# A change to a kernel

A Trainium2 kernel in raw Bass. Each change is traced through the code before it is run; then its result is given, and at the end why.

## The inputs

From the reference program:

~~~python
kernel_name = 'mk_macaron_d1_jaxref_r4_5df440'
~~~

The reference program's inputs, by name, type and shape:

~~~text
L0_attn_x: float32 [1, 4096, 256]
L0_attn_wq: float32 [256, 256]
L0_attn_bq: float32 [256]
L0_attn_wk: float32 [256, 256]
L0_attn_bk: float32 [256]
L0_attn_wv: float32 [256, 256]
L0_attn_bv: float32 [256]
L0_attn_wo: float32 [256, 256]
L0_attn_bo: float32 [256]
L0_ffn_wqkv: float32 [2, 256, 1536]
L0_ffn_q_scale: float32 [2, 64]
L0_ffn_k_scale: float32 [2, 64]
L0_ffn_wo: float32 [2, 512, 256]
L0_ffn_ln_g: float32 [2, 256]
L0_ffn_ln_b: float32 [2, 256]
L0_ffn_w1: float32 [2, 256, 1364]
L0_ffn_b1: float32 [2, 1364]
L0_ffn_w2: float32 [2, 682, 256]
L0_ffn_b2: float32 [2, 256]
~~~

## The kernel

This version passes the check below. Parts that the changes do not touch are left out, as marked.

~~~python
from collections import namedtuple
from contextlib import ExitStack
import numpy as np
import concourse.bass as bass
from concourse import mybir
F32 = mybir.dt.float32
BF16 = mybir.dt.bfloat16
ALU = mybir.AluOpType
ACT = mybir.ActivationFunctionType
AX = mybir.AxisListType
P = 128
D = 256
KC = D // P
S = 4096
NT = S // P
DEPTH = 2
WH = 8
WD = 64
INNER = WH * WD
HID = int(D * 4 * 2 / 3)
NC = -(-HID // P)
NH = 16
HD = D // NH
GT = 4
NG = NT // GT
# ... lines 26 to 32 stand in the diff
    return Tile(2 * p + slot, 2 * (p + before) + slot, slot, p + before)
def exists(pair, odd, ahead):
    return not isinstance(pair, int) or 0 <= 2 * pair + odd + ahead < NT
def pass_gate(eng, sem, semaphore, value):
    eng.wait_ge(semaphore, value)
    eng.sem_inc(sem.gates_passed, 1)
def stepped(eng, step, first, last):
    for s in range(first, 2):
        step(s // 2, s % 2)
    with eng.Fori(1, NT // 2 - 1) as pair:
        for odd in range(2):
            step(pair, odd)
    for s in range(NT - 2, last + 1):
        step(s // 2, s % 2)
def window_attention(nc, m, sem, before):
    with ExitStack() as ctx:
        def sb(name, shape, dt=F32):
            return ctx.enter_context(nc.sbuf_tensor(name + m.tag, shape, dt))
        def ps(name, shape, dt=F32):
            return ctx.enter_context(nc.psum_tensor(name + m.tag, shape, dt))
        X, h = m.X, sb("h", [P, 2, D])
        hT = sb("hT", [P, 2, KC, P])
        rope_raw = sb("rope_raw", [P, 2, 4, WD])
        rope = sb("rope", [P, 2, 4, WD])
        squares = sb("squares", [P, 2, INNER])
        ssq = sb("ssq", [P, 2, 2 * WH])
        rnorm = sb("rnorm", [P, 2, 2 * WH])
# ... lines 60 to 66 stand in the diff
        smax = sb("smax", [P, 2, WH])
        nbias = sb("nbias", [P, 2, WH])
        probs = sb("probs", [P, 2, WH, 2 * P])
# ... lines 70 to 84 stand in the diff
            nc.sync.dma_start(m.wqkv[:], m.wqkv_dram[m.layer]).then_inc(sem.w_attn_in, 16)
            nc.sync.dma_start(m.scales[:], m.scales_dram[m.layer].partition_broadcast(P)).then_inc(sem.w_attn_in, 16)
            nc.sync.dma_start(m.wo[:], m.wo_dram[m.layer]).then_inc(sem.w_attn_in, 16)
            def load(pair, odd):
                a = tile_at(pair, before, odd)
                if exists(pair, odd, -2):
                    sp.wait_ge(sem.hT_made, a.count - 1)
                    sp.wait_ge(sem.rope_made, a.count - 1)
                nc.sync.dma_start(h[:, a.slot, 0:P], X[:, a.place, 0:P]).then_inc(sem.h_in[a.slot], 16)
                nc.sync.dma_start(h[1:P, a.slot, P:D], X[0:P - 1, a.place, P:D]).then_inc(sem.h_in[a.slot], 16)
                last = m.zeros[0:1, 0:P] if not exists(pair, odd, -1) else X[P - 1:P, a.place - 1, P:D]
                nc.sync.dma_start(h[0:1, a.slot, P:D], last).then_inc(sem.h_in[a.slot], 16)
                nc.sync.dma_start(rope_raw[:, a.slot], m.rope_dram[a.place]).then_inc(sem.rope_in[a.slot], 16)
            for s in range(2):
                load(s // 2, s % 2)
            with sp.Fori(1, NT // 2) as pair:
                for odd in range(2):
                    load(pair, odd)
            for dst, src in m.mlp_weights(m.layer):
                nc.sync.dma_start(dst, src).then_inc(sem.w_mlp_in, 16)
        @block.tensor
        def _(pe):
            def step(pair, odd):
                cur, nxt, nxt2, prv = (tile_at(pair, before, odd, k) for k in (0, 1, 2, -1))
                is_cur, is_nxt, is_nxt2, is_prv = (exists(pair, odd, k) for k in (0, 1, 2, -1))
                is_prv2 = exists(pair, odd, -2)
                if is_cur:
                    pe.wait_ge(sem.qk_rotated, cur.count + 1)
                    for c, slot in ((0, QT), (1, KT)):
                        if is_prv:
                            pe.wait_ge(sem.masked, WH * prv.count + 4 + 2 * c)
                        for j in range(WH // 2):
                            mm = nc.tensor.transpose(ring[:, slot, j * P:(j + 1) * P], qk[:, c, j * P:(j + 1) * P], m.ident[:])
                        mm.then_inc(sem.qkT_made, 1)
                if is_nxt2:
                    pe.wait_ge(sem.h_in[nxt2.slot], 48 * nxt2.turn + 48)
                    if is_prv:
                        pe.wait_ge(sem.masked, WH * prv.count + 8)
                    elif is_nxt:
                        pe.wait_ge(sem.hT_copied, nxt.count + 1)
                    for c in range(KC):
# ... lines 126 to 188 stand in the diff
                    for c in range(KC):
# ... lines 190 to 200 stand in the diff
            def step(pair, odd):
                cur, nxt, nxt2, prv = (tile_at(pair, before, odd, k) for k in (0, 1, 2, -1))
# ... lines 203 to 230 stand in the diff
        @block.vector
        def _(dve):
            def step(pair, odd):
                cur, nxt, nxt2, prv = (tile_at(pair, before, odd, k) for k in (0, 1, 2, -1))
# ... lines 235 to 272 stand in the diff
                    H = WD // 2
                    nc.vector.tensor_tensor(cr[:, :, :, 0:H], raw[:, :, :, H:WD],
# ... lines 275 to 284 stand in the diff
            def scale_tables(pair, odd, ahead):
                a = tile_at(pair, before, odd, ahead)
                pool.wait_ge(sem.rope_in[a.slot], 16 * a.turn + 16)
                if exists(pair, odd, ahead - 2):
# ... lines 289 to 316 stand in the diff
        def sb(name, shape, dt=F32):
            return ctx.enter_context(nc.sbuf_tensor(name + m.tag, shape, dt))
        def ps(name, shape, dt=F32):
            return ctx.enter_context(nc.psum_tensor(name + m.tag, shape, dt))
        X, h = m.X, sb("mh", [P, GT, D])
        stats = sb("stats", [P, GT, nc.vector.BN_STATS_DIM])
        mv = sb("mv", [P, GT, 2])
        shifted_var = sb("shifted_var", [P, GT])
        rstd = sb("rstd", [P, GT])
        hn = sb("hn", [P, GT, D])
        hT = sb("mhT", [P, KC, GW])
        gate = sb("gate", [P, 2, GW])
        u = sb("u", [P, NC, GW])
        xb = sb("xb", [P, GT, D])
        turn_ps = ps("turn_ps", [P, 2, 4, P])
        ag_ps = ps("ag_ps", [P, 2, 2, GW])
        y_ps = ps("y_ps", [P, 2, 512])
        block = ctx.enter_context(nc.Block())
        def groups(eng, body):
            with eng.Fori(0, NG - 1) as g:
                body(g, before + g, True)
            body(NG - 1, before + NG - 1, False)
        @block.sync
        def _(sp):
            def load(g, count, first):
                if not first:
                    sp.wait_ge(sem.ln_applied, GT * count)
                nc.sync.dma_start(h[:, :, 0:P], X[:, bass.ds(g * GT, GT), 0:P]).then_inc(sem.mh_in, 16)
                nc.sync.dma_start(h[1:P, :, P:D], X[0:P - 1, bass.ds(g * GT, GT), P:D]).then_inc(sem.mh_in, 16)
                before_group = m.zeros[0:1, 0:P] if first else X[P - 1:P, g * GT - 1, P:D]
                nc.sync.dma_start(h[0:1, 0, P:D], before_group).then_inc(sem.mh_in, 16)
                nc.sync.dma_start(h[0:1, 1:GT, P:D], X[P - 1:P, bass.ds(g * GT, GT - 1), P:D]).then_inc(sem.mh_in, 16)
            load(0, before, True)
            with sp.Fori(1, NG) as g:
                load(g, before + g, False)
        @block.tensor
        def _(pe):
            def turn(count):
                for t in range(GT):
# ... lines 356 to 358 left out
                    for c in range(KC):
                        mm = nc.tensor.transpose(turn_ps[:, t % 2, c], hn[:, t, c * P:(c + 1) * P], m.ident[:])
                    mm.then_inc(sem.mhT_made, 1)
            pe.wait_ge(sem.w_mlp_in, m.w_mlp_count(before))
            turn(before)
            def body(g, count, more):
                pe.wait_ge(sem.mhT_copied, GT * count + GT)
                for c, w in enumerate(widths):
                    if c >= 2:
                        pe.wait_ge(sem.u_made, NC * count + c - 1)
                    for half in range(2):
                        for k in range(KC):
                            mm = nc.tensor.matmul(ag_ps[0:w, c % 2, half], m.w1[:, k, half * HID + c * P:half * HID + c * P + w],
                                                  hT[:, k], start=(k == 0), stop=(k == KC - 1))
# ... lines 373 to 375 left out
                for t in range(GT):
# ... lines 377 to 380 left out
                    for c, w in enumerate(widths):
# ... lines 382 to 386 left out
        def _(act):
            act.wait_ge(sem.w_mlp_in, m.w_mlp_count(before))
            def body(g, count, more):
                for c, w in enumerate(widths):
# ... lines 391 to 396 left out
        def _(dve):
            def layernorm(count):
# ... lines 399 to 401 left out
                for t in range(GT):
                    pass_gate(dve, sem, sem.stats_made, GT * count + t + 1)
                    nc.vector.bn_aggr(mv[:, t], stats[:, t]).then_inc(sem.mv_made, 1)
                dve.wait_ge(sem.rstd_made, count + 1)
                for t in range(GT):
                    nc.vector.tensor_scalar(hn[:, t], h[:, t], mv[:, t, 0:1], rstd[:, t:t + 1], ALU.subtract, ALU.mult).then_inc(sem.ln_applied, 1)
            def hidden(c, w, count):
                dve.wait_ge(sem.gelu_made, NC * count + c + 1)
                nc.vector.scalar_tensor_tensor(out=u[0:w, c], in0=ag_ps[0:w, c % 2, 0], scalar=m.b1[0:w, 0, c:c + 1],
                                               in1=gate[0:w, c % 2], op0=ALU.add, op1=ALU.mult).then_inc(sem.u_made, 1)
            def copy_turned(t, count):
                dve.wait_ge(sem.mhT_made, GT * count + t + 1)
                for k in range(KC):
                    mm = nc.vector.tensor_scalar(hT[:, k, t * P:(t + 1) * P], turn_ps[:, t % 2, k],
                                                 m.ln[:, 0, k:k + 1], m.ln[:, 1, k:k + 1], ALU.mult, ALU.add)
                mm.then_inc(sem.mhT_copied, 1)
            dve.wait_ge(sem.w_mlp_in, m.w_mlp_count(before))
            layernorm(before)
            for t in range(GT):
                copy_turned(t, before)
            def body(g, count, more):
                for c, w in enumerate(widths):
                    if c == 2 and more:
                        layernorm(count + 1)
                    if c == 0 and not isinstance(count, int) or c == 0 and count > before:
# ... lines 427 to 431 left out
                for t in range(GT):
# ... lines 433 to 435 left out
                    nc.vector.tensor_tensor(X[:, g * GT + t], xb[:, t], y_ps[:, t % 2, 0:D], ALU.add).then_inc(sem.mx_added, 1)
            groups(dve, body)
        @block.gpsimd
        def _(pool):
            def rstds(count):
                pass_gate(pool, sem, sem.mv_made, GT * count + GT)
                nc.gpsimd.tensor_scalar(shifted_var[:], mv[:, :, 1], EPS, None, ALU.add).then_inc(sem.eps_added, 1)
                pool.wait_ge(sem.eps_added, count + 1)
                nc.gpsimd.tensor_tensor(rstd[:], shifted_var[:], m.minus_half[:, 0:GT], ALU.pow).then_inc(sem.rstd_made, 1)
            pool.wait_ge(sem.w_mlp_in, m.w_mlp_count(before))
            rstds(before)
            def body(g, count, more):
                if not isinstance(count, int) or count > before:
                    pool.wait_ge(sem.mx_added, GT * count)
                nc.gpsimd.tensor_tensor(xb[:], X[:, bass.ds(g * GT, GT)], m.b2[:].unsqueeze(1).broadcast_to([P, GT, D]), ALU.add).then_inc(sem.xb_made, 1)
# ... lines 451 to 455 left out
def rejoin(nc, m, sem, base, scale, store, normalise):
    X = m.X
    with ExitStack() as ctx:
        def sb(name, shape, dt=F32):
            return ctx.enter_context(nc.sbuf_tensor(name + m.tag, shape, dt))
# ... lines 461 to 467 left out
        joined, stats_made, mv_made, eps_added, rstd_made = (
            ctx.enter_context(nc.semaphore(n + m.tag)) for n in ("joined", "jstats_made", "jmv_made", "jeps", "jrstd_made"))
# ... lines 470 to 473 left out
        def _(sp):
            for q in range(NQ if base is not None else 0):
                if scale is None:
                    nc.sync.dma_start(X[:, q * CT:(q + 1) * CT], chunk(base, q)).then_inc(base_in[q], 16)
# ... lines 478 to 482 left out
        def _(act):
            if store is not None:
                for q in range(NQ):
                    act.wait_ge(joined, q + 1)
                    nc.scalar.dma_start(chunk(store, q), X[:, q * CT:(q + 1) * CT]).then_inc(stored[q], 16)
# ... lines 488 to 490 left out
        def _(dve):
            if scale is not None:
                for q in range(NQ):
                    dve.wait_ge(base_in[q], 16)
                    x = X[:, q * CT:(q + 1) * CT].rearrange("p t d -> p (t d)")
                    nc.vector.scalar_tensor_tensor(out=x, in0=x, scalar=scale, in1=part[:, q % 2].rearrange("p t d -> p (t d)"),
                                                   op0=ALU.mult, op1=ALU.add).then_inc(joined, 1)
            if normalise:
                for q in range(NQ):
# ... lines 500 to 505 left out
                    for t in range(CT):
                        nc.vector.bn_stats(stats[:, t], X[:, q * CT + t]).then_inc(stats_made, 1)
# ... lines 508 to 515 left out
        def _(pool):
            if normalise:
                for q in range(NQ):
                    pool.wait_ge(mv_made, CT * (q + 1))
                    nc.gpsimd.tensor_scalar(shifted_var[:], mv[:, :, 1], EPS, None, ALU.add).then_inc(eps_added, 1)
                    pool.wait_ge(eps_added, q + 1)
                    nc.gpsimd.tensor_tensor(rstd[:], shifted_var[:], m.minus_half[:, 0:CT], ALU.pow).then_inc(rstd_made, 1)
def project_heads(nc, m, sem):
    X = m.X
    with ExitStack() as ctx:
        def sb(name, shape, dt=F32):
            return ctx.enter_context(nc.sbuf_tensor(name, shape, dt))
        def ps(name, shape, dt=F32):
            return ctx.enter_context(nc.psum_tensor(name, shape, dt))
# ... lines 530 to 538 left out
        tab = sb("c_tab", [P, 2, 2, 2, HD])
# ... lines 540 to 553 left out
        def _(sp):
            nc.sync.dma_start(w[:], m.cwqkv_dram).then_inc(w_in, 16)
            nc.sync.dma_start(bias[:], m.cbias_dram.partition_broadcast(P)).then_inc(w_in, 16)
            def load(pair, odd):
# ... lines 558 to 562 left out
                nc.sync.dma_start(x[:, a.slot], X[:, a.place]).then_inc(tile_in[a.slot], 16)
                nc.sync.dma_start(tab[:, a.slot], m.crope_dram[a.place]).then_inc(tile_in[a.slot], 16)
# ... lines 565 to 580 left out
        def _(pe):
            def step(pair, odd):
# ... lines 583 to 615 left out
        def _(act):
            def step(pair, odd):
                if exists(pair, odd, 1):
                    a = tile_at(pair, 0, odd, 1)
                    act.wait_ge(xT_made, a.count + 1)
                    nc.scalar.copy(xT[:, a.slot], xT_ps[:, 0:D].rearrange("p (c t) -> p c t", t=P)).then_inc(xT_copied, 1)
                if exists(pair, odd, -1):
# ... lines 623 to 626 left out
                    nc.scalar.copy(parts[:, a.slot, :, 0], rot[:, a.slot]).then_inc(high_made, 1)
                    act.wait_ge(rest_made, a.count + 1)
                    nc.scalar.copy(parts[:, a.slot, :, 1], rest[:, a.slot]).then_inc(mid_made, 1)
                if exists(pair, odd, -2):
# ... lines 631 to 633 left out
                    for qk in range(2):
                        act.wait_ge(partsT_made, 2 * a.count + 1 + qk)
                        nc.scalar.copy(partsT[:, a.slot, 6 * qk:6 * qk + 6], partsT_ps[:, qk, 0:6]).then_inc(partsT_copied, 1)
            stepped(act, step, -1, NT + 1)
        @block.vector
        def _(dve):
            dve.wait_ge(w_in, 32)
            def step(pair, odd):
                if exists(pair, odd, 0):
# ... lines 643 to 646 left out
                    nc.vector.tensor_tensor(qkb[:, a.slot].rearrange("p c n -> p (c n)"), qk_ps[:], bias[:, 0:2 * D], ALU.add).then_inc(qk_biased, 1)
                    pass_gate(dve, sem, v_summed, a.count + 1)
                    nc.vector.tensor_tensor(m.V[:, a.place, :, 0:HD], v_ps[:, 0:D].rearrange("p (h d) -> p h d", d=HD),
                                            bias[:, 2 * D:3 * D].rearrange("p (h d) -> p h d", d=HD), ALU.add).then_inc(v_biased, 1)
# ... lines 651 to 654 left out
                    nc.vector.tensor_tensor(turned[:, a.slot].rearrange("p c (h d) -> p c h d", d=HD),
                                            qkb[:, a.slot].rearrange("p c (h d) -> p c h d", d=HD),
                                            tab[:, a.slot, :, 0].unsqueeze(2).broadcast_to([P, 2, NH, HD]), ALU.mult).then_inc(turned_made, 1)
# ... lines 658 to 665 left out
        def _(pool):
            nc.gpsimd.memset(m.V[:, :, :, HD:HD + 1], 1.0)
            def step(pair, odd):
# ... lines 669 to 687 left out
                nc.gpsimd.tensor_tensor(rot[:, a.slot], turned[:, a.slot], crossed[:, a.slot], ALU.add).then_inc(rot_made, 1)
# ... lines 689 to 718 left out
def causal_attention(nc, m, sem):
    with ExitStack() as ctx:
        def sb(name, shape, dt=F32):
            return ctx.enter_context(nc.sbuf_tensor(name, shape, dt))
        def ps(name, shape, dt=F32):
            return ctx.enter_context(nc.psum_tensor(name, shape, dt))
# ... lines 725 to 730 left out
        probs = sb("d_probs", [P, 4, 2, GW])
# ... lines 732 to 741 left out
        o_ps = ps("d_o", [P, 2, 512])
# ... lines 743 to 772 left out
        def _(pe):
            def chunk(h, b, i, slot):
# ... lines 775 to 778 left out
                last = c == t // GT
# ... lines 780 to 800 left out
            def scores(h, b, n):
# ... lines 802 to 837 left out
            def body(h, b, more):
                for quad in range(NQUAD):
# ... lines 840 to 843 left out
                    for j in range(2):
                        if quad + 1 < NQUAD:
                            scores(h, b, 2 * quad + 2 + j)
                        elif more:
                            scores(h + 1, 1 - b, j)
# ... lines 849 to 854 left out
        def _(act):
            act.sem_inc(exp_made, FREE_ST)
            act.sem_inc(o_read, FREE_O)
            def copy_sums(h, g):
                quad = (g + 1) * (g + 2) // 2 - 1
                act.wait_ge(pv_done, FREE_PROBS + len(PAIRS) * h + 2 * quad + 2)
                nc.scalar.copy(sums[:, g % 2], o_ps[:, g % 2]).then_inc(o_read, 1)
            def body(h, b, more):
                for n, (g, j0) in enumerate(PAIRS):
# ... lines 864 to 866 left out
                    nc.scalar.activation(probs[:, n % 4, :, col:GW], st[:, n % 2, :, col:GW], ACT.Exp).then_inc(exp_made, 1)
# ... lines 868 to 872 left out
        def _(dve):
            def split_maxima(h):
                nc.vector.tensor_reduce(neg_max[:], chunk_max[:], AX.X, ALU.max, negate=True).then_inc(max_made, 1)
# ... lines 876 to 883 left out
            def item(h, b, which, more):
                n, slot = item_count(h, which, more), item_slot(h, b, which, more)
                kind, i = which
                if kind == "chunk":
# ... lines 888 to 890 left out
                    nc.vector.tensor_reduce(chunk_max[:, t, c:c + 1], s_ps[:, slot, 0:w], AX.X, ALU.max).then_inc(s_read, 1)
# ... lines 892 to 901 left out
                else:
                    pass_gate(dve, sem, s_made, n + 1)
                    nc.vector.tensor_reduce(m.O[:, GT * i:GT * (i + 1), h],
                                            s_ps[:, slot].rearrange("p (t c d) -> p t d c", t=GT, c=4)[:, :, 0:HD + 1],
                                            AX.X, ALU.add).then_inc(s_read, 1)
# ... lines 907 to 917 left out
        def _(pool):
# ... lines 919 to 921 left out
            def body(h, b, more):
                if more:
                    pass_gate(pool, sem, pv_done, FREE_PROBS + len(PAIRS) * h)
                    nc.gpsimd.tensor_copy(vh[:, 1 - b, :, 0:HD + 1], m.V[:, :, h + 1]).then_inc(v_in, 1)
            heads(pool, body)
def project_out(nc, m, sem):
    X = m.X
    with ExitStack() as ctx:
        def sb(name, shape, dt=F32):
            return ctx.enter_context(nc.sbuf_tensor(name, shape, dt))
        def ps(name, shape, dt=F32):
            return ctx.enter_context(nc.psum_tensor(name, shape, dt))
        names = "e_w_in recip_made o_made oT_made oT_copied y_made base_made joined".split()
        w_in, recip_made, o_made, oT_made, oT_copied, y_made, base_made, joined = (ctx.enter_context(nc.semaphore("e_" + n)) for n in names)
# ... lines 936 to 940 left out
        oT = sb("e_oT", [P, 2, KC, P])
# ... lines 942 to 944 left out
        oT_ps = ps("e_oT_ps", [P, 2, 512])
        y_ps = ps("e_y_ps", [P, 2, 512])
        block = ctx.enter_context(nc.Block())
        @block.sync
        def _(sp):
            nc.sync.dma_start(w[:], m.cwo_dram).then_inc(w_in, 16)
            nc.sync.dma_start(bias[:], m.cbo_dram.partition_broadcast(P)).then_inc(w_in, 16)
            def load(pair, odd):
                a = tile_at(pair, 0, odd)
                if exists(pair, odd, -2):
                    sp.wait_ge(base_made, a.count - 1)
                nc.sync.dma_start(mid[:, a.slot], m.mid_dram[bass.ts(a.place, P)]).then_inc(mid_in[a.slot], 16)
# ... lines 957 to 962 left out
        def _(pe):
            def step(pair, odd):
                if exists(pair, odd, 0):
                    a = tile_at(pair, 0, odd)
                    pe.wait_ge(o_made, a.count + 1)
                    if exists(pair, odd, -2):
                        pe.wait_ge(oT_copied, a.count - 1)
                    for c in range(KC):
                        mm = nc.tensor.transpose(oT_ps[:, a.slot, c * P:(c + 1) * P], o[:, a.slot, c * P:(c + 1) * P], m.ident[:])
                    mm.then_inc(oT_made, 1)
                if exists(pair, odd, -1):
                    a = tile_at(pair, 0, odd, -1)
                    pe.wait_ge(oT_copied, a.count + 1)
# ... lines 976 to 979 left out
                    for c in range(KC):
                        mm = nc.tensor.matmul(y_ps[:, a.slot, 0:D], oT[:, a.slot, c], w[:, c], start=(c == 0), stop=(c == KC - 1))
                    mm.then_inc(y_made, 1)
            stepped(pe, step, 0, NT)
        @block.scalar
        def _(act):
            def step(pair, odd):
                if exists(pair, odd, 0):
                    a = tile_at(pair, 0, odd)
                    act.wait_ge(oT_made, a.count + 1)
                    if exists(pair, odd, -2):
                        act.wait_ge(y_made, a.count - 1)
                    nc.scalar.copy(oT[:, a.slot], oT_ps[:, a.slot, 0:D].rearrange("p (c t) -> p c t", t=P)).then_inc(oT_copied, 1)
                if exists(pair, odd, -1):
                    a = tile_at(pair, 0, odd, -1)
                    act.wait_ge(joined, a.count + 1)
                    nc.scalar.dma_start(m.late_dram[bass.ts(a.place, P)], late[:, a.slot]).then_inc(late_out[a.slot], 16)
            stepped(act, step, 0, NT)
# ... lines 998 to 1000 left out
        def _(dve):
            def step(pair, odd):
                if exists(pair, odd, 0):
                    a = tile_at(pair, 0, odd)
                    nc.vector.reciprocal(recip[:, a.slot], m.O[:, a.place, :, HD]).then_inc(recip_made, 1)
                    pass_gate(dve, sem, recip_made, a.count + 1)
                    if exists(pair, odd, -2):
                        pass_gate(dve, sem, oT_made, a.count - 1)
                    nc.vector.tensor_tensor(o[:, a.slot].rearrange("p (h d) -> p h d", d=HD), m.O[:, a.place, :, 0:HD],
                                            recip[:, a.slot].unsqueeze(2).broadcast_to([P, NH, HD]), ALU.mult).then_inc(o_made, 1)
                if exists(pair, odd, -1):
                    a = tile_at(pair, 0, odd, -1)
                    dve.wait_ge(base_made, a.count + 1)
                    if exists(pair, odd, -3):
                        dve.wait_ge(late_out[a.slot], 16 * a.turn)
                    dve.wait_ge(y_made, a.count + 1)
                    nc.vector.tensor_tensor(late[:, a.slot], base[:, a.slot], y_ps[:, a.slot, 0:D], ALU.add).then_inc(joined, 1)
                    pass_gate(dve, sem, joined, a.count + 1)
                    nc.vector.tensor_copy(X[:, a.place], late[:, a.slot])
            stepped(dve, step, 0, NT)
        @block.gpsimd
        def _(pool):
            pool.wait_ge(w_in, 32)
            def step(pair, odd):
                if exists(pair, odd, 0):
                    a = tile_at(pair, 0, odd)
                    pool.wait_ge(mid_in[a.slot], 16 * a.turn + 16)
                    if exists(pair, odd, -2):
                        pool.wait_ge(joined, a.count - 1)
# ... lines 1030 to 1036 stand in the diff
class Memory:
    pass
def window_masks():
    i, j = np.arange(P)[:, None], np.arange(P)[None, :]
    own = np.where(j > i, NEG, 0.0)
    past = np.where(j < i, NEG, 0.0)
    even, odd = np.concatenate([own, past], 1), np.concatenate([past, own], 1)
    first = np.concatenate([own, np.full((P, P), NEG)], 1)
    return np.stack([even, odd, first], 1).astype(np.float32)
def window_tables():
    half = np.arange(0, WD, 2, dtype=np.float32)
    inv = (np.float32(1.0) / np.float32(10000.0) ** (half / np.float32(WD))).astype(np.float32)
    t = np.arange(S, dtype=np.float32)
    freqs = t[:, None] * inv[None, :]
    base = (half + np.float32(0.4 * WD)) / np.float32(1.4 * WD)
    power = (t - np.float32(S // 2)) / np.float32(P // 2)
    scale = base[None, :].astype(np.float64) ** power[:, None].astype(np.float64)
    two = lambda a: np.concatenate([a, a], -1)
    cos, sin = two(np.cos(freqs.astype(np.float64))), np.sin(freqs.astype(np.float64))
    sin = np.concatenate([-sin, sin], -1)
    scale = two(scale)
    tables = np.stack([8.0 * cos * scale, 8.0 * sin * scale, cos / scale, sin / scale], 1)
    return np.ascontiguousarray(tables.reshape(NT, P, 4, WD).astype(np.float32))
def build(nc, a, out, stage=99):
    with ExitStack() as ctx:
        m, made = Memory(), {}
        def sb(name, shape, dt=F32):
            return ctx.enter_context(nc.sbuf_tensor(name, shape, dt))
# ... lines 1065 to 1068 left out
        sem = namedtuple("Semaphores", made)(**made)
        m.X = sb("X", [P, NT, D])
        m.ident = sb("ident", [P, P])
# ... lines 1072 to 1076 left out
        m.minus_half = sb("minus_half", [P, 2 * WH])
        m.wqkv = sb("wqkv", [P, KC, 3 * INNER])
        m.wo = sb("wo", [P, INNER // P, D])
        m.scales = sb("scales", [P, 4, WD])
# ... lines 1081 to 1085 left out
        m.wqkv_dram = a["wqkv"].rearrange("l (c p) n -> l p c n", p=P)
        m.wo_dram = a["wo"].rearrange("l (c p) n -> l p c n", p=P)
        m.scales_dram = a["scales"]
        m.rope_dram = a["rope"]
# ... lines 1090 to 1106 left out
        m.half = lambda h, b: (h - b) // 2
        m.w_mlp_count = lambda before: before * (16 * 6 // NG) + 96
        m.w_attn_count = lambda before: before * (48 // (NT // 2)) + 48
        with nc.Block() as block:
            @block.sync
            def _(sp):
                nc.sync.dma_start(m.ident[:], a["ident"]).then_inc(sem.consts_in, 16)
# ... lines 1114 to 1118 left out
            def _(pool):
                nc.gpsimd.memset(m.zeros[:], 0.0)
                nc.gpsimd.memset(m.minus_half[:], -0.5)
# ... lines 1122 to 1155 left out
def arrays(i):
    f = lambda n: np.ascontiguousarray(i["L0_" + n])
    swap = lambda s: np.concatenate([s[:, WD // 2:], s[:, :WD // 2]], 1)
# ... lines 1159 to 1163 left out
    return {
        "x": f("attn_x").reshape(S, D),
        "wqkv": f("ffn_wqkv"), "wo": f("ffn_wo"), "scales": np.ascontiguousarray(np.stack([qs, swap(qs), ks, swap(ks)], 1)),
# ... lines 1167 to 1170 left out
        "rope": window_tables(), "masks": window_masks(), "ident": np.eye(P, dtype=np.float32),
# ... lines 1172 to 1183 left out
~~~

## The check

Each version is built for the chip and then run in the instruction-level simulator with its race detector on. The run must end, and the outputs must be finite and agree with the reference within bounds. A version can fail by a data race, a semaphore race, a deadlock, NaN or inf, wrong values, a read of memory that it has not written, or a refusal by the build. The simulator fills memory that was never written with NaN and refuses most reads of bytes that still belong to an earlier tile.

## Change 1, to the kernel above

~~~diff
--- before.py
+++ after.py
@@ -26,7 +26,6 @@
 GW = GT * P
 NEG = -1e30
 EPS = 1e-5
-HEAD_ORDER = [0, 2, 1, 3, 4, 6, 5, 7]
 Tile = namedtuple("Tile", "place count slot turn")
 def tile_at(pair, before, odd, ahead=0):
     p, slot = pair + (odd + ahead) // 2, (odd + ahead) % 2
@@ -60,7 +59,7 @@
         turned = sb("turned", [P, 2, INNER])
         crossed = sb("crossed", [P, 2, INNER])
         qk = sb("qk", [P, 2, INNER])
-        qT = sb("qT", [P, WH // 2, P])
+        qT = sb("qT", [P, WH // 2, 2, P])
         kT = sb("kT", [P, WH // 2, 2, P])
         v = sb("v", [P, 2, INNER])
         scores = sb("scores", [P, WH, 2 * P])
@@ -70,15 +69,14 @@
         psum_row = sb("psum_row", [P, 2, WH])
         rsum = sb("rsum", [P, 2, WH])
         probsT = sb("probsT", [P, WH, 2, P])
-        o = sb("o", [P, INNER])
         oT = sb("oT", [P, INNER // P, P])
         qkv_ps = ps("qkv_ps", [P, 3, INNER])
-        out_ps = ps("out_ps", [P, INNER])
+        o_ps = ps("o_ps", [P, INNER // P, P])
         ring = ps("ring", [P, 4, INNER])
         QT, KT, HT = 0, 1, 2
         PT = [3, 0, 1, 2]
         SC = [3, 0, 1, 2]
-        OS = 3
+        OUT = 3
         block = ctx.enter_context(nc.Block())
         @block.sync
         def _(sp):
@@ -126,63 +124,60 @@
                         mm = nc.tensor.transpose(ring[:, HT, c * P:(c + 1) * P], h[:, nxt2.slot, c * P:(c + 1) * P], m.ident[:])
                     mm.then_inc(sem.hT_made, 1)
                 if is_prv:
-                    for n in range(4):
-                        pe.wait_ge(sem.probs_made, WH * prv.count + 2 * n + 2)
+                    for n in range(WH // 2):
+                        pe.wait_ge(sem.probs_normal, WH * prv.count + 2 * n + 2)
                         if n == 0 and is_prv2:
-                            pe.wait_ge(sem.o_made, prv.count)
+                            pe.wait_ge(sem.x_added, prv.count)
                         if n in (1, 2) and is_cur:
-                            pe.wait_ge(sem.qkT_copied, 2 * cur.count + n)
+                            pe.wait_ge(sem.qkT_copied, 3 * cur.count + n + 1)
                         if n == 3 and is_nxt2:
                             pe.wait_ge(sem.hT_copied, nxt2.count + 1)
                         for i in range(2):
                             for b in range(2):
                                 mm = nc.tensor.transpose(ring[:, PT[n], (2 * i + b) * P:(2 * i + b + 1) * P],
-                                                         probs[:, prv.slot, HEAD_ORDER[2 * n + i], b * P:(b + 1) * P], m.ident[:])
+                                                         probs[:, prv.slot, 2 * n + i, b * P:(b + 1) * P], m.ident[:])
                         mm.then_inc(sem.pT_made, 1)
                 if is_cur:
-                    pe.wait_ge(sem.qkT_copied, 2 * cur.count + 2)
+                    pe.wait_ge(sem.qkT_copied, 3 * cur.count + 3)
                     if not is_prv:
-                        pe.wait_ge(sem.window_cleared, before // (NT // 2) * 2 + 2)
+                        pe.wait_ge(sem.window_cleared, before // (NT // 2) * 4 + 4)
                         pe.wait_ge(sem.hT_copied, nxt2.count + 1)
-                    for half in range(2):
+                    for n in range(WH // 2):
                         if is_prv:
-                            pe.wait_ge(sem.pT_copied, 4 * prv.count + 2 * half + 2)
-                        for n in range(4):
-                            head = 4 * half + n
-                            row = WD * (head % 2)
-                            mm = nc.tensor.matmul(ring[:, SC[2 * half + n % 2], (n // 2) * 2 * P:(n // 2 + 1) * 2 * P],
-                                                  qT[row:row + WD, head // 2],
-                                                  kT[row:row + WD, head // 2].rearrange("p b t -> p (b t)"), start=True, stop=True)
-                            if n >= 2:
-                                mm.then_inc(sem.scores_made, 1)
+                            pe.wait_ge(sem.pT_copied, 4 * prv.count + n + 1)
+                        for i in range(2):
+                            mm = nc.tensor.matmul(ring[:, SC[n], i * 2 * P:(i + 1) * 2 * P], qT[:, n, i],
+                                                  kT[:, n].rearrange("p b t -> p (b t)"), start=True, stop=True)
+                        mm.then_inc(sem.scores_made, 1)
                 if is_prv:
                     pe.wait_ge(sem.pT_copied, 4 * prv.count + 4)
                     pe.wait_ge(sem.v_copied, prv.count + 1)
-                    if is_cur:
-                        pe.wait_ge(sem.masked, WH * cur.count + 2)
-                    for head in range(WH):
+                    if is_prv2:
+                        pe.wait_ge(sem.oT_copied, prv.count)
+                    for n in range(WH // 2):
                         for b in range(2):
-                            mm = nc.tensor.matmul(ring[:, OS, head * WD:(head + 1) * WD], probsT[:, head, b],
-                                                  v[:, b, head * WD:(head + 1) * WD], start=(b == 0), stop=(b == 1))
+                            for i in range(2):
+                                mm = nc.tensor.matmul(o_ps[i * WD:(i + 1) * WD, n], v[:, b, (2 * n + i) * WD:(2 * n + i + 1) * WD],
+                                                      probsT[:, 2 * n + i, b], start=(b == 0), stop=(b == 1))
                     mm.then_inc(sem.o_summed, 1)
-                if is_nxt:
-                    pe.wait_ge(sem.hT_copied, nxt.count + 1)
-                    if not exists(pair, odd, 0):
+                if is_nxt2:
+                    pe.wait_ge(sem.hT_copied, nxt2.count + 1)
+                    if not is_nxt:
                         pe.wait_ge(sem.w_attn_in, m.w_attn_count(before))
-                    if is_cur:
-                        pe.wait_ge(sem.qk_read, cur.count + 1)
+                    else:
+                        pe.wait_ge(sem.qk_read, nxt.count + 1)
                     for j in range(2):
                         for c in range(KC):
-                            mm = nc.tensor.matmul(qkv_ps[:, j], hT[:, nxt.slot, c], m.wqkv[:, c, j * INNER:(j + 1) * INNER],
+                            mm = nc.tensor.matmul(qkv_ps[:, j], hT[:, nxt2.slot, c], m.wqkv[:, c, j * INNER:(j + 1) * INNER],
                                                   start=(c == 0), stop=(c == KC - 1))
                     mm.then_inc(sem.qk_made, 1)
                 if is_prv:
-                    pe.wait_ge(sem.o_made, prv.count + 1)
-                    if is_prv2:
-                        pe.wait_ge(sem.x_added, prv.count)
+                    pe.wait_ge(sem.oT_copied, prv.count + 1)
+                    if is_cur:
+                        pe.wait_ge(sem.masked, WH * cur.count + 2)
                     for j in range(INNER // P):
-                        mm = nc.tensor.transpose(out_ps[:, j * P:(j + 1) * P], o[:, j * P:(j + 1) * P], m.ident[:])
-                    mm.then_inc(sem.oT_made, 1)
+                        mm = nc.tensor.matmul(ring[:, OUT, 0:D], oT[:, j], m.wo[:, j], start=(j == 0), stop=(j == INNER // P - 1))
+                    mm.then_inc(sem.out_made, 1)
                 if is_nxt:
                     if is_cur:
                         pe.wait_ge(sem.v_copied, cur.count + 1)
@@ -190,11 +185,6 @@
                         mm = nc.tensor.matmul(qkv_ps[:, 2], hT[:, nxt.slot, c], m.wqkv[:, c, 2 * INNER:3 * INNER],
                                               start=(c == 0), stop=(c == KC - 1))
                     mm.then_inc(sem.v_made, 1)
-                if is_prv:
-                    pe.wait_ge(sem.oT_copied, prv.count + 1)
-                    for j in range(INNER // P):
-                        mm = nc.tensor.matmul(out_ps[:, 0:D], oT[:, j], m.wo[:, j], start=(j == 0), stop=(j == INNER // P - 1))
-                    mm.then_inc(sem.out_made, 1)
             stepped(pe, step, -2, NT)
         @block.scalar
         def _(act):
@@ -203,28 +193,29 @@
                 is_cur, is_nxt, is_nxt2, is_prv = (exists(pair, odd, k) for k in (0, 1, 2, -1))
                 if is_cur:
                     act.wait_ge(sem.qkT_made, 2 * cur.count + 1)
-                    nc.scalar.copy(qT[:], ring[:, QT].rearrange("p (j t) -> p j t", t=P)).then_inc(sem.qkT_copied, 1)
+                    for i in range(2):
+                        rows = slice(i * WD, (i + 1) * WD)
+                        nc.scalar.copy(qT[rows, :, i], ring[rows, QT].rearrange("p (j t) -> p j t", t=P)).then_inc(sem.qkT_copied, 1)
                     act.wait_ge(sem.qkT_made, 2 * cur.count + 2)
                     nc.scalar.copy(kT[:, :, cur.slot], ring[:, KT].rearrange("p (j t) -> p j t", t=P)).then_inc(sem.qkT_copied, 1)
                 if is_nxt2:
                     act.wait_ge(sem.hT_made, nxt2.count + 1)
                     nc.scalar.copy(hT[:, nxt2.slot], ring[:, HT, 0:D].rearrange("p (c t) -> p c t", t=P)).then_inc(sem.hT_copied, 1)
                 if is_prv:
-                    for n in range(4):
+                    for n in range(WH // 2):
                         act.wait_ge(sem.pT_made, 4 * prv.count + n + 1)
-                        a = HEAD_ORDER[2 * n]
-                        nc.scalar.copy(probsT[:, a:a + 3:2], ring[:, PT[n]].rearrange("p (i b t) -> p i b t", i=2, b=2)).then_inc(sem.pT_copied, 1)
+                        nc.scalar.copy(probsT[:, 2 * n:2 * n + 2], ring[:, PT[n]].rearrange("p (i b t) -> p i b t", i=2, b=2)).then_inc(sem.pT_copied, 1)
                 if is_cur:
-                    for n, head in enumerate(HEAD_ORDER):
-                        if n % 4 == 0:
-                            act.wait_ge(sem.nbias_made, 2 * cur.count + n // 4 + 1)
+                    for head in range(WH):
+                        if head % 4 == 0:
+                            act.wait_ge(sem.nbias_made, 2 * cur.count + head // 4 + 1)
                         nc.scalar.activation(probs[:, cur.slot, head], scores[:, head], ACT.Exp,
                                              bias=nbias[:, cur.slot, head:head + 1], scale=rnorm[:, cur.slot, head:head + 1],
                                              accum_out=psum_row[:, cur.slot, head:head + 1]).then_inc(sem.probs_made, 1)
-                if is_nxt:
-                    act.wait_ge(sem.qk_made, nxt.count + 1)
-                    if is_cur:
-                        act.wait_ge(sem.ssq_made, cur.count + 1)
+                if is_nxt2:
+                    act.wait_ge(sem.qk_made, nxt2.count + 1)
+                    if is_nxt:
+                        act.wait_ge(sem.ssq_made, nxt.count + 1)
                     for j in range(2):
                         nc.scalar.activation(squares[:, j], qkv_ps[:, j], ACT.Square).then_inc(sem.squared, 1)
             stepped(act, step, -2, NT)
@@ -235,38 +226,39 @@
                 is_cur, is_nxt, is_nxt2, is_prv = (exists(pair, odd, k) for k in (0, 1, 2, -1))
                 if is_cur:
                     mask = m.mask_first if not is_prv else m.masks[:, cur.slot]
-                    for n, head in enumerate(HEAD_ORDER):
-                        if n % 2 == 0:
-                            pass_gate(dve, sem, sem.scores_made, 4 * cur.count + n // 2 + 1)
-                        c = n % 2
-                        nc.vector.tensor_tensor_reduce(out=scores[:, head], in0=ring[:, SC[n // 2], c * 2 * P:(c + 1) * 2 * P], in1=mask,
+                    for head in range(WH):
+                        n, i = head // 2, head % 2
+                        if i == 0:
+                            pass_gate(dve, sem, sem.scores_made, 4 * cur.count + n + 1)
+                        nc.vector.tensor_tensor_reduce(out=scores[:, head], in0=ring[:, SC[n], i * 2 * P:(i + 1) * 2 * P], in1=mask,
                                                        scale=1.0, scalar=-3e38, op0=ALU.add, op1=ALU.max,
                                                        accum_out=smax[:, cur.slot, head:head + 1]).then_inc(sem.masked, 1)
-                        if n % 4 == 3:
-                            k = 4 * (n // 4)
-                            dve.wait_ge(sem.masked, WH * cur.count + n + 1)
+                        if head % 4 == 3:
+                            k = 4 * (head // 4)
+                            dve.wait_ge(sem.masked, WH * cur.count + head + 1)
                             nc.vector.scalar_tensor_tensor(out=nbias[:, cur.slot, k:k + 4], in0=smax[:, cur.slot, k:k + 4], scalar=-1.0,
                                                            in1=rnorm[:, cur.slot, k:k + 4], op0=ALU.mult, op1=ALU.mult).then_inc(sem.nbias_made, 1)
                 if is_prv:
-                    dve.wait_ge(sem.probs_made, WH * prv.count + WH)
-                    nc.vector.reciprocal(rsum[:, prv.slot], psum_row[:, prv.slot]).then_inc(sem.rsum_made, 1)
-                    dve.wait_ge(sem.rsum_made, prv.count + 1)
                     dve.wait_ge(sem.o_summed, prv.count + 1)
-                    nc.vector.tensor_tensor(o[:].rearrange("p (h d) -> p h d", d=WD), ring[:, OS].rearrange("p (h d) -> p h d", d=WD),
-                                            rsum[:, prv.slot].unsqueeze(2).broadcast_to([P, WH, WD]), ALU.mult).then_inc(sem.o_made, 1)
+                    nc.vector.tensor_copy(oT[:], o_ps[:]).then_inc(sem.oT_copied, 1)
                 if is_cur:
                     dve.wait_ge(sem.v_made, cur.count + 1)
                     nc.vector.tensor_copy(v[:, cur.slot], qkv_ps[:, 2]).then_inc(sem.v_copied, 1)
-                if is_prv:
-                    dve.wait_ge(sem.oT_made, prv.count + 1)
-                    nc.vector.tensor_copy(oT[:], out_ps[:].rearrange("p (j t) -> p j t", t=P)).then_inc(sem.oT_copied, 1)
-                if is_nxt:
-                    dve.wait_ge(sem.squared, 2 * nxt.count + 2)
-                    dve.wait_ge(sem.rope_made, nxt.count + 1)
-                    if is_cur:
-                        dve.wait_ge(sem.qk_rotated, cur.count + 1)
+                    for half in range(2):
+                        k = 4 * half
+                        dve.wait_ge(sem.probs_made, WH * cur.count + k + 4)
+                        nc.vector.reciprocal(rsum[:, cur.slot, k:k + 4], psum_row[:, cur.slot, k:k + 4]).then_inc(sem.rsum_made, 1)
+                        dve.wait_ge(sem.rsum_made, 2 * cur.count + half + 1)
+                        for head in range(k, k + 4):
+                            nc.vector.tensor_scalar(probs[:, cur.slot, head], probs[:, cur.slot, head],
+                                                    rsum[:, cur.slot, head:head + 1], None, ALU.mult).then_inc(sem.probs_normal, 1)
+                if is_nxt2:
+                    dve.wait_ge(sem.squared, 2 * nxt2.count + 2)
+                    dve.wait_ge(sem.rope_made, nxt2.count + 1)
+                    if is_nxt:
+                        dve.wait_ge(sem.qk_rotated, nxt.count + 1)
                     raw = qkv_ps[:, 0:2].rearrange("p c (h d) -> p c h d", d=WD)
-                    tab = rope[:, nxt.slot].rearrange("p (c f) d -> p c f d", f=2)
+                    tab = rope[:, nxt2.slot].rearrange("p (c f) d -> p c f d", f=2)
                     nc.vector.tensor_tensor(turned[:].rearrange("p c (h d) -> p c h d", d=WD), raw,
                                             tab[:, :, 0].unsqueeze(2).broadcast_to([P, 2, WH, WD]), ALU.mult)
                     cr = crossed[:].rearrange("p c (h d) -> p c h d", d=WD)
@@ -275,10 +267,12 @@
                                             tab[:, :, 1, 0:H].unsqueeze(2).broadcast_to([P, 2, WH, H]), ALU.mult)
                     nc.vector.tensor_tensor(cr[:, :, :, H:WD], raw[:, :, :, 0:H],
                                             tab[:, :, 1, H:WD].unsqueeze(2).broadcast_to([P, 2, WH, H]), ALU.mult).then_inc(sem.qk_read, 1)
-                    nc.vector.tensor_reduce(ssq[:, nxt.slot], squares[:].rearrange("p c (h d) -> p (c h) d", d=WD), AX.X, ALU.add).then_inc(sem.ssq_made, 1)
+                    nc.vector.tensor_reduce(ssq[:, nxt2.slot], squares[:].rearrange("p c (h d) -> p (c h) d", d=WD), AX.X, ALU.add).then_inc(sem.ssq_made, 1)
                 if is_prv:
                     dve.wait_ge(sem.out_made, prv.count + 1)
-                    nc.vector.tensor_tensor(X[:, prv.place], X[:, prv.place], out_ps[:, 0:D], ALU.add).then_inc(sem.x_added, 1)
+                    nc.vector.tensor_tensor(X[:, prv.place], X[:, prv.place], ring[:, OUT, 0:D], ALU.add).then_inc(sem.x_added, 1)
+            for i in range(2):
+                nc.vector.memset(qT[i * WD:(i + 1) * WD, :, 1 - i], 0.0).then_inc(sem.window_cleared, 1)
             stepped(dve, step, -2, NT)
         @block.gpsimd
         def _(pool):
@@ -289,28 +283,30 @@
                     pool.wait_ge(sem.qk_read, a.count - 1)
                 nc.gpsimd.tensor_tensor(rope[:, a.slot], rope_raw[:, a.slot], m.scales[:], ALU.mult).then_inc(sem.rope_made, 1)
             def step(pair, odd):
-                cur, nxt, prv = (tile_at(pair, before, odd, k) for k in (0, 1, -1))
-                if exists(pair, odd, 2):
-                    if not exists(pair, odd, 0) and not exists(pair, odd, 1):
+                cur, nxt, nxt2 = (tile_at(pair, before, odd, k) for k in (0, 1, 2))
+                if exists(pair, odd, 3):
+                    if not exists(pair, odd, 2):
                         pool.wait_ge(sem.w_attn_in, m.w_attn_count(before))
-                    scale_tables(pair, odd, 2)
-                if not exists(pair, odd, 1):
+                    scale_tables(pair, odd, 3)
+                if not exists(pair, odd, 2):
                     return
-                pass_gate(pool, sem, sem.ssq_made, nxt.count + 1)
-                nc.gpsimd.tensor_scalar(ssq[:, nxt.slot], ssq[:, nxt.slot], 1e-24, None, ALU.max).then_inc(sem.ssq_kept, 1)
-                pool.wait_ge(sem.ssq_kept, nxt.count + 1)
-                nc.gpsimd.tensor_tensor(rnorm[:, nxt.slot], ssq[:, nxt.slot], m.minus_half[:, 0:2 * WH], ALU.pow).then_inc(sem.rnorm_made, 1)
+                pass_gate(pool, sem, sem.ssq_made, nxt2.count + 1)
+                nc.gpsimd.tensor_scalar(ssq[:, nxt2.slot], ssq[:, nxt2.slot], 1e-24, None, ALU.max).then_inc(sem.ssq_kept, 1)
+                pool.wait_ge(sem.ssq_kept, nxt2.count + 1)
                 if exists(pair, odd, 0):
-                    pool.wait_ge(sem.qkT_made, 2 * cur.count + 2)
+                    pool.wait_ge(sem.probs_made, WH * cur.count + WH)
+                nc.gpsimd.tensor_tensor(rnorm[:, nxt2.slot], ssq[:, nxt2.slot], m.minus_half[:, 0:2 * WH], ALU.pow).then_inc(sem.rnorm_made, 1)
                 nc.gpsimd.tensor_tensor(turned[:, 1], turned[:, 1], crossed[:, 1], ALU.add).then_inc(sem.k_turned, 1)
+                if exists(pair, odd, 1):
+                    pool.wait_ge(sem.qkT_made, 2 * nxt.count + 2)
                 nc.gpsimd.tensor_tensor(qk[:, 0], turned[:, 0], crossed[:, 0], ALU.add)
-                pool.wait_ge(sem.rnorm_made, nxt.count + 1)
-                pool.wait_ge(sem.k_turned, nxt.count + 1)
+                pool.wait_ge(sem.rnorm_made, nxt2.count + 1)
+                pool.wait_ge(sem.k_turned, nxt2.count + 1)
                 nc.gpsimd.tensor_tensor(qk[:, 1].rearrange("p (h d) -> p h d", d=WD), turned[:, 1].rearrange("p (h d) -> p h d", d=WD),
-                                        rnorm[:, nxt.slot, WH:2 * WH].unsqueeze(2).broadcast_to([P, WH, WD]), ALU.mult).then_inc(sem.qk_rotated, 1)
+                                        rnorm[:, nxt2.slot, WH:2 * WH].unsqueeze(2).broadcast_to([P, WH, WD]), ALU.mult).then_inc(sem.qk_rotated, 1)
             nc.gpsimd.memset(kT[:, :, 1], 0.0).then_inc(sem.window_cleared, 1)
             nc.gpsimd.memset(v[:, 1], 0.0).then_inc(sem.window_cleared, 1)
-            stepped(pool, step, -2, NT)
+            stepped(pool, step, -3, NT)
 def mlp(nc, m, sem, before):
     widths = [min(P, HID - c * P) for c in range(NC)]
     with ExitStack() as ctx:
@@ -1030,7 +1026,7 @@
                     nc.gpsimd.tensor_tensor(base[:, a.slot], mid[:, a.slot], bias[:], ALU.add).then_inc(base_made, 1)
             stepped(pool, step, 0, NT)
 ATTENTION_SEMS = """h_in:2 rope_in:2 w_attn_in rope_made hT_made hT_copied qkT_made qkT_copied pT_made pT_copied
-    scores_made masked nbias_made probs_made rsum_made o_summed o_made oT_made oT_copied out_made x_added
+    scores_made masked nbias_made probs_made rsum_made probs_normal o_summed oT_copied out_made x_added
     qk_made v_made v_copied squared qk_read ssq_made ssq_kept rnorm_made k_turned qk_rotated window_cleared""".split()
 MLP_SEMS = """mh_in w_mlp_in stats_made mv_made eps_added rstd_made ln_applied mhT_made mhT_copied ag_made gelu_made
     u_made y_made xb_made mx_added""".split()
~~~

### Trace

1. Hunks in order.
   - HEAD_ORDER is removed.
   - `qT` grows to [P, 4, 2, P]. `o` goes, `out_ps` becomes `o_ps` [P, 4, P] (one bank), and `OS` becomes `OUT = 3` in `ring`.
   - PE: probabilities are transposed after `probs_normal`. Scores use a padded `qT`, PV writes `o_ps` in halves, the q/k projection moves from `nxt` to `nxt2`, and the output product goes to ring bank 3.
   - Act: two half copies into `qT`, so `qkT_copied` counts 3 per tile. Squares move to `nxt2`.
   - DVE: heads in natural order, `oT` copied from `o_ps`, probs scaled in place, rotary work on `nxt2`, two memsets of `qT`.
   - Pool: the norm stage moves to `nxt2`, `scale_tables` to ahead 3, first step -3.
   - Semaphores: `o_made` and `oT_made` leave, `probs_normal` enters.

2. Padded `qT`. Act writes `qT[rows, :, i]` for rows 0-63 with i=0 and rows 64-127 with i=1. DVE clears `qT[i * WD:(i + 1) * WD, :, 1 - i]`, the other two quarters. All bytes are written and the four regions are disjoint. PE's first scores wait `before // (NT // 2) * 4 + 4`: 4 in layer 0, 8 in layer 1. Two increments come from DVE and two from Pool per layer, so the value needs every one. Act overwrites `qT` only after `qkT_made` of the current tile, whose transposes follow the previous scores in PE order. That closes it.

3. Ring banks. Does any bank get a new writer before its reader ends?
   - Bank 0 holds QT, PT[1], SC[1]. The QT transpose waits masked 8*prv+4 (heads 0-3), PT[1] waits `qkT_copied` 3*cur+2 (both q copies), and SC[1] waits `pT_copied` 4*prv+2.
   - Bank 1 uses 8*prv+6, 3*cur+3 and 4*prv+3. Bank 2 uses 8*prv+8, then `hT_copied`, then 4*prv+4.
   - Bank 3 holds PT[0], SC[0], OUT. PT[0] waits `x_added` at prv.count, SC[0] waits `pT_copied`, and OUT waits masked 8*cur+2.
   
   Each bank is guarded.

4. PV groups in `o_ps`. For n=0 the order is b=0,i=0 (start, partitions 0-63), b=0,i=1 (start, partitions 64-127), b=1,i=0, b=1,i=1. Two groups are open in one bank. The Trainium skill's PSUM page says a start clears the bank's bits only on the 32-partition quadrants written, and groups in different quadrants are independent. Quadrants 0-1 and 2-3 do not meet, and n=1 starts after n=0 has finished. Row i*64+d of `oT[:, n]` is inner index 128n+64i+d, which matches `wo`'s "(c p) n". Layout is right.

5. `o_ps` and `oT` reuse. PV waits `oT_copied` prv.count. DVE's next `oT` copy follows its own wait on `out_made` at the end of the preceding step. Ordered.

6. Normalisation. DVE waits `probs_made` 8*cur+4, then 8*cur+8, and waits `rsum_made` 2*cur+half+1 before scaling. PE waits `probs_normal` 8*prv+2n+2, which covers heads 2n and 2n+1. Matches.

7. `rnorm` now has nxt2's slot, the same as cur's. Pool waits `probs_made` 8*cur+8 before the pow, so the exps and `nbias` of cur have finished with it. `qk` is rewritten only after `qkT_made` 2*nxt+2, meaning PE step s+1, whose input comes from Pool step s-1. No cycle there.

8. Pool's lookahead of 3. The printed helper is `return not isinstance(pair, int) or 0 <= 2 * pair + odd + ahead < NT`: inside `Fori` every tile counts as existing. `stepped` runs s=-3..1 statically, then `Fori(1, NT // 2 - 1)`, then static from NT-2=30. With NT=32 the loop covers pairs 1 to 14, hence s=2 to 29.
   - First trip, s=-3: pair -2, odd 1. Ahead 3 is tile 0, ahead 2 is -1, so Pool waits the weights, scales table 0 and returns.
   - s=2 (pair 1, odd 0): ahead 3 is tile 5. `p = 1 + 3//2 = 2`, slot 1, turn 2. `rope_in[1]` must be 48, after tiles 1, 3, 5. Met.
   - s=28 (pair 14, odd 0): ahead 3 is tile 31. p=15, slot 1, turn 15, value 256. Slot 1 receives 16 loads of 16, so 256 is reached.
   - s=29 (pair 14, odd 1): ahead 3 is tile 32. `p = 14 + (1+3)//2 = 16`, slot 0, turn 16. The wait `pool.wait_ge(sem.rope_in[a.slot], 16 * a.turn + 16)` asks for 272.

9. Can 272 be reached in layer 0? Sync issues `load` for s=0, 1 and then `Fori(1, NT // 2)`, pairs 1 to 15: tiles 0 to 31. Slot 0 gets tiles 0, 2, ..., 30, sixteen loads of 16, total 256. The loads after that are MLP weights on `w_mlp_in`. Nothing else printed in this phase raises `rope_in`. Would the static tail have excluded this tile? It would (`0 <= 32 < 32` is false), but the dynamic trip comes first and the predicate there is always true. The largest lookahead before the change was 2, and 29+2=31 was in range.

10. Consequence. Pool stops in `scale_tables` of s=29, before the norm stage of its nxt2, tile 31. `qk_rotated` stays at 31 while PE step 31 waits `qk_rotated` >= 32. PE stops, then Act and DVE stop on `qkT_made` and `scores_made`. Could layer 1's first rope load supply the missing 16? That load belongs to a later attention phase, after an MLP whose X needs tile 31's attention result, which never comes. The wait cannot be satisfied.

11. Weighing. The masks, bank guards, PV groups and normalisation trace clean. The one fault is Pool's over-reach by one tile in the final loop trip, met on every schedule in the first layer. The forecast is a hang: Pool waiting for `rope_in[0]` at 272 with 256 available.

Verdict before the run: it deadlocks (chance of passing: 3 in 100).

### Result

The version deadlocked.

~~~text
DeadlockException: Deadlock detected!
simulate(): machine quiescent with 7 timeline(s) still parked — deadlock:
  Core 0: PL waits for SP, SP waits for PL.
  The program has branches, so an instruction said to be still to come may never run.
  Core 0: PL is stuck at I-14886 (FusedRegOps, just before kernel.py:284): rope_in0 (Sem102) is 256 and must be >= 272. SP I-292 (DMACopy, kernel.py:95) adds 16 on each pass of its loop, and SP is stuck in that loop at I-2217; 3 more instructions would add to it.
  Core 0: SP is stuck at I-2217 (EventSemaphore, just before kernel.py:340): barrier_Pool_Activation_PE_DVE_SP_release (Sem97) is 0 and must be >= 1. PL I-2220 (EventSemaphore) would add 4, but comes 17 instructions after I-14886, where PL is stuck; 9 more instructions would add to it.
  Core 0: ACT is stuck at I-1431 (TensorCopy, kernel.py:198): qkT_made (Sem108) is 62 and must be >= 63. PE I-445 (Matmult, kernel.py:115) adds 1 on each pass of its loop, and PE is stuck in that loop at I-1000; 23 more instructions would add to it.
  Core 0: PE is stuck at I-1000 (RegisterAlu, just before kernel.py:115): qk_rotated (Sem131) is 31 and must be >= 32. PL I-2029 (TensorTensor, kernel.py:305) adds 1 on each pass of its loop, and PL is stuck in that loop at I-14886; 11 more instructions would add to it.
  Core 0: DVE is stuck at I-1934 (EventSemaphore, just before kernel.py:233): scores_made (Sem112) is 124 and must be >= 125. PE I-478 (Matmult, kernel.py:149) adds 1 on each pass of its loop, and PE is stuck in that loop at I-1000; 47 more instructions would 
~~~

## Trying a fix

Steps 8 to 10 found this: Pool, at `rope_in0` 256 of 272, is in the last `Fori` trip asking for tile 32. Its lookahead of 3 needs one more pair in the static tail, where `exists` can refuse; other engines keep theirs.

~~~diff
--- before.py
+++ after.py
@@ -36,11 +36,11 @@
     eng.wait_ge(semaphore, value)
     eng.sem_inc(sem.gates_passed, 1)
-def stepped(eng, step, first, last):
+def stepped(eng, step, first, last, tail=1):
     for s in range(first, 2):
         step(s // 2, s % 2)
-    with eng.Fori(1, NT // 2 - 1) as pair:
+    with eng.Fori(1, NT // 2 - tail) as pair:
         for odd in range(2):
             step(pair, odd)
-    for s in range(NT - 2, last + 1):
+    for s in range(NT - 2 * tail, last + 1):
         step(s // 2, s % 2)
 def window_attention(nc, m, sem, before):
@@ -307,5 +307,5 @@
             nc.gpsimd.memset(kT[:, :, 1], 0.0).then_inc(sem.window_cleared, 1)
             nc.gpsimd.memset(v[:, 1], 0.0).then_inc(sem.window_cleared, 1)
-            stepped(pool, step, -3, NT)
+            stepped(pool, step, -3, NT, 2)
 def mlp(nc, m, sem, before):
     widths = [min(P, HID - c * P) for c in range(NC)]
~~~

Pool's loop now ends at s=27, whose furthest table is tile 30. Static s=28 scales tile 31, and static s=29 skips tile 32 but still normalises tile 31, so PE gets `qk_rotated` 32. Every other caller keeps its old bounds. The remaining risk is a fault in the tail or in the second layer that the hang hid; the waits on the reused buffers and banks trace clean, so a pass is likely. Chance of passing: 88 in 100.

The patched version passed the check.

The run bears out the fault and the forecast; the patched version was not run on a chip. The patch cures the fault: the tables of tiles 0 to 31 are still scaled, and Pool no longer waits for tile 32's load, which is never issued. It adds no wait and keeps the lookahead of 3; one pair of Pool's steps moves from the loop into unrolled code. Lowering Pool's table lookahead to 2 would be another place to mend, untested.

## Why change 1 failed

Inside `Fori`, `pair` is a register, so `exists` accepts every lookahead and only the loop's bounds keep a step in range. Before the change those bounds left room for a lookahead of 2 and no more; the static tail alone can refuse a tile past the last one.

A chip would hang too (not run): the wait is unsatisfiable in the program itself, and the Trainium skill's page on hangs lists such waits as a cause.

The trace in hindsight. The forecast was right, by the real cause. Steps 8 and 9 decided it, and both hold; step 10's chain agrees with the message. The result settles step 10's doubt about layer 1's loads: SP is parked at the barrier that Pool must reach. The deadlock alone did not settle the buffer, bank, `o_ps` and normalisation checks of steps 2 to 7. The patched version leaves every line of those steps as it was and passed, which bears them out under the check and says nothing about the chip.

To carry over. When a change raises how far ahead a loop step looks, and the existence test is constant true for a loop register, compute the tile at the loop's last trip and compare the semaphore value it awaits with the total that the producer can add before it must itself wait for that engine.
